# A change to a kernel

A Trainium2 kernel in raw Bass. Each change is traced through the code before it is run; then its result is given, and at the end why.

## The inputs

From the reference program:

~~~python
kernel_name = 'mk_adaln_d1_jaxref_r4_08cac4'
~~~

The reference program's inputs, by name, type and shape:

~~~text
L0_attn_X: float32 [2, 2048, 512]
L0_attn_S_n: float32 [2, 512]
L0_attn_W_Q: float32 [512, 512]
L0_attn_hh_b: float32 [512]
L0_attn_gn_weight: float32 [512]
L0_attn_gn_bias: float32 [512]
L0_ffn_lut: float32 [16]
L0_ffn_gate_idx: int32 [1376, 512]
L0_ffn_up_idx: int32 [1376, 512]
L0_ffn_down_idx: int32 [512, 1376]
L0_c: float32 [2, 512]
L0_wmod: float32 [512, 3072]
~~~

## The kernel

This version passes the check below. Parts that the changes do not touch are left out, as marked.

~~~python
from contextlib import ExitStack, contextmanager
import numpy as np
import concourse.bass as bass
from concourse import mybir
F32 = mybir.dt.float32
F16 = mybir.dt.float16
I32 = mybir.dt.int32
ALU = mybir.AluOpType
ACT = mybir.ActivationFunctionType
AX = mybir.AxisListType.X
RMAX = bass.bass_isa.ReduceOp.max
P = 128
BATCH, T, C = 2, 2048, 512
BLK = 512
A = BLK // P
K = C // P
NB = T // BLK
F = 1376
J = -(-F // P)
F_LAST = F - (J - 1) * P
GRP, GSZ = 32, 16
ROPE = 64
S = 2
G = BATCH * NB // S
LUT = 16
# ... lines 26 to 28 left out
SA, CA, GA, SB, CB, GB = range(6)
NCH = 3 * J
AHEAD = 4
SUMMED = AHEAD * NB + 6
# ... lines 33 to 35 left out
class Steps:
    def __init__(self, eng, sem):
        self.eng, self.sem, self.base, self.n = eng, sem, 0, 0
    def mark(self, ins):
        ins.then_inc(self.sem, 1)
        self.n += 1
    def wait(self):
        self.eng.wait_ge(self.sem, self.base + self.n)
# ... lines 44 to 54 left out
def reach(eng, sem, value):
    if not isinstance(value, int) or value > 0:
        eng.wait_ge(sem, value)
def build(nc, x, wq, hh_b, gn_w, gn_b, lut, idx, c_t, wmod, cos, sin, out):
    x2_dram = nc.dram_tensor("x2_dram", (BATCH, NB, P, A * C), F32, kind="Internal").ap()
    bias_dram = nc.dram_tensor("bias_dram", (BATCH, P, K * C), F32, kind="Internal").ap()
    x_toks = x.rearrange("b (m a p) n -> b m p a n", p=P, a=A)
    x2_rows = x2_dram.rearrange("b m p (q n) -> b m p q n", q=A)
    out_rows = out.rearrange("b (m p q) n -> b m p q n", p=P, q=A)
    with ExitStack() as ctx:
        def sb(name, shape, dt):
            return ctx.enter_context(nc.sbuf_tensor(name, shape, dt))
        def sem(name):
            return ctx.enter_context(nc.semaphore(name))
        w_all = sb("w_all", [P, 2 * NCH * BLK], F16)
        W = [w_all[:, h * NCH * BLK:(h + 1) * NCH * BLK] for h in range(2)]
        MOD_AT = (0, 8, NCH, 16, NCH + 16, NCH + 24)
        DIAG_AT = 24
        mod_w = [w_all[:, at * BLK:at * BLK + 2 * K * C].bitcast(F32).rearrange("p (k n) -> p k n", k=K)
                 for at in MOD_AT]
        diag = w_all[:, DIAG_AT * BLK:DIAG_AT * BLK + V * P].rearrange("p (v n) -> p v n", v=V)
        hid = [sb(f"hid{h}", [P, J * S * BLK], F16) for h in range(2)]
        h2 = [sb(f"h2_{h}", [P, S, K, BLK], F16) for h in range(2)]
        work = sb("work", [P, 2 * A * C], F32)
        H = work[:, 0:A * C].rearrange("p (a n) -> p a n", a=A)
        hq_all = work[:, A * C:2 * A * C].bitcast(F16)
        hq = [hq_all[:, h * K * BLK:(h + 1) * K * BLK].rearrange("p (k n) -> p k n", k=K) for h in range(2)]
        R = [sb(f"R{i}", [P, A * C], F32) for i in range(2)]
        xa = sb("xa", [P, A, C], F32)
        h32 = sb("h32", [P, 2, BLK], F32)
        sq = sb("sq", [P, 2, BLK], F32)
        WQ = [sb(f"WQ{h}", [P, K, C], F16) for h in range(2)]
        cosT = sb("cosT", [P, T // P * (ROPE // 2)], F32)
        sinT = sb("sinT", [P, T // P * (ROPE // 2)], F32)
        hhS = sb("hhS", [P, C], F32)
        gaB = sb("gaB", [P, BATCH, C], F32)
        gbB = sb("gbB", [P, BATCH, C], F32)
        sg = sb("sg", [P, S, BLK], F32)
        ident = sb("ident", [P, P], F32)
        vec = sb("vec", [P, 5, K, BATCH], F32)
        gnw = sb("gnw", [P, K], F32)
        gnb = sb("gnb", [P, K], F32)
        cT = sb("cT", [P, K, BATCH], F32)
        lutS = sb("lutS", [P, LUT], F32)
        lutH = sb("lutH", [P, 2, LUT], F32)
        lut16 = sb("lut16", [P, LUT], F16)
        lutQ = sb("lutQ", [P, 2, LUT // 2], F32)
        esel = sb("esel", [P, P // 2], F32)
        shift = sb("shift", [P, 1], F32)
# ... lines 104 to 110 stand in the diff
        ps = ctx.enter_context(nc.psum_tensor("ps", [P, 8 * BLK], F32))
        def bank(i):
            return ps[:, i * BLK:(i + 1) * BLK]
        GU, TB, QY = (0, 1, 2, 3), (4, 5), (6, 7)
        def part(t, i):
            return t[:, i * BLK:(i + 1) * BLK]
        onehot = [hid[i][:, 0:LUT * BLK].rearrange("p (v h n) -> p v h n", v=V, h=2) for i in range(2)]
        idx_sum = [hid[i][:, LUT * BLK:(LUT + 4) * BLK].bitcast(I32).rearrange("p (h n) -> p h n", h=2)
# ... lines 119 to 124 stand in the diff
        pairs = [[part(work, g) for g in range(8)], [part(R[g // 4], g % 4) for g in range(8)]]
        (c_wqmax, c_wqall, c_sq, c_isq, c_s, c_is, c_sh, c_kappa, c_kappa2, c_e, c_tmp) = \
            (col[:, i:i + 1] for i in range(11))
        def idx_loaded(w, par):
            if isinstance(w, int) and w < SUMMED:
                return 16 * (w - par) + 32
            return 8 * (w - par) + 16 + 8 * SUMMED
        x_in = sem("x_in"); x_in_h = sem("x_in_h"); rows_in = [sem("rows_in0"), sem("rows_in1")]
# ... lines 133 to 139 stand in the diff
        vec_ready = sem("vec_ready"); row_ready = sem("row_ready")
        wq_max = sem("wq_max"); wq_ready = sem("wq_ready")
        ln_stats = sem("ln_stats"); xn_ready = sem("xn_ready"); xt_ready = sem("xt_ready")
        h32_ready = sem("h32_ready"); hi_ready = sem("hi_ready"); lo_ready = sem("lo_ready")
        q_ready = sem("q_ready"); q_taken = sem("q_taken"); pre_tanh = sem("pre_tanh"); tanh_ready = sem("tanh_ready")
        centered = sem("centered"); squared = sem("squared"); sq_summed = sem("sq_summed")
        g_ready = sem("g_ready"); gt_ready = sem("gt_ready"); x2_ready = sem("x2_ready")
        lut_split = sem("lut_split"); esel_ready = sem("esel_ready"); diag_ready = sem("diag_ready")
        idx_used = sem("idx_used"); idx16_ready = sem("idx16_ready")
        onehot_ready = sem("onehot_ready"); w_sum = sem("w_sum")
        bias_rows_ready = sem("bias_rows_ready"); bias_out = sem("bias_out"); rows_added = [sem("rows_added0"), sem("rows_added1")]
        bit_ready = sem("bit_ready"); w_hi = sem("w_hi"); pool_pairs = sem("pool_pairs")
        pairs_ready = sem("pairs_ready"); w_built = sem("w_built")
        gu_ready = sem("gu_ready"); silu_ready = sem("silu_ready"); hd_ready = sem("hd_ready")
        hid_hi_ready = sem("hid_hi_ready"); hid_ready = sem("hid_ready")
        y_ready = sem("y_ready"); o_ready = sem("o_ready")
        block = ctx.enter_context(nc.Block())
        SELECT_AFTER = [u * 7 // 4 for u in range(NCH - SUMMED)]
        LN_A = [0, 1, 2, 3, 8, 9, 10, 11]
        LN_B = [4, 5, 6, 7, 12, 13, 14, 15]
        R_A = [0, 1, 2, 3, 6, 7, 8, 9]
# ... lines 161 to 169 stand in the diff
                    for d in range(2):
                        sp.dma_start(idx_sum[par][d * HALF:(d + 1) * HALF],
                                     idx[w].rearrange("(h p) n -> p h n", h=2)).then_inc(idx_in[par], 16)
                else:
                    reach(sp, idx_used, w - 1 - SUMMED)
                    sp.dma_start(idx_sel[par], idx[w] if isinstance(w, int) else
                                 idx[bass.ds(w, 1)].squeeze(0)).then_inc(idx_in[par], 16)
            def load_rows(r, src):
                sp.dma_start(R[r].rearrange("p (q n) -> p q n", q=A), src).then_inc(rows_in[r], 16)
# ... lines 179 to 182 left out
            sp.dma_start(cT[:], c_t).then_inc(const_in, 16)
            sp.dma_start(lutS[:], lut.partition_broadcast(P)).then_inc(const_in, 16)
            sp.dma_start(hhS[:], hh_b.partition_broadcast(P)).then_inc(const_in, 16)
            sp.dma_start(gnw[:], gn_w).then_inc(const_in, 16)
            sp.dma_start(gnb[:], gn_b).then_inc(const_in, 16)
            wq_f32 = hid[0][:, 0:2 * K * C].bitcast(F32).rearrange("p (k n) -> p k n", k=K)
            mod_v = wmod.rearrange("(k p) (s n) -> s p k n", p=P, s=6)
            def load_mod(s):
                sp.dma_start(mod_w[s], mod_v[s]).then_inc(mod_in[s], 16)
            load_mod(SA)
            sp.dma_start(wq_f32, wq.rearrange("(k p) n -> p k n", p=P)).then_inc(wq_in, 16)
            load_mod(CA)
            load_x(x_toks[0, 0], 0)
            load_idx(0, 0)
            load_idx(1, 1)
            load_mod(GA)
            sp.dma_start(cosT[:], cos).then_inc(rope_in, 16)
            sp.dma_start(sinT[:], sin).then_inc(rope_in, 16)
            load_rows(0, rows_of_block(0, 0))
            for s in (SB, CB, GB):
                load_mod(s)
            for w in range(2, AHEAD):
                load_idx(w, w % 2)
            def store_bias(b):
                sp.wait_ge(bias_rows_ready, b + 1)
                sp.dma_start(bias_dram[b], bias_rows[b]).then_inc(bias_out, 16)
            for q in range(NB):
                if q == 0:
                    store_bias(0)
                if q + 1 < NB:
                    load_x(x_toks[0, q + 1], q + 1)
# ... lines 214 to 239 stand in the diff
                for par in range(2):
                    load_idx(2 * i + par, par)
            load_idx(NCH - 1, 0)
            def load_ffn_block(blk):
                load_x(x2_rows[blk // NB, blk % NB], LN_B[blk])
            def out_rows_of(g, s, first):
                blk = g * S + s
                with sp.Fori(first, first + A // 2) as q:
                    sp.wait_ge(o_ready, blk * A + q + 1)
                    sp.dma_start(out_rows[blk // NB, blk % NB, :, bass.ds(q, 1), :].squeeze(1),
                                 R[R_D[blk] % 2][:, bass.ds(q * C, C)]).then_inc(y_out[R_D[blk] % 2], 16)
            def down_io(g):
                for s in range(S):
# ... lines 253 to 255 left out
                    if g == 0 and s == 1:
                        load_x(x_toks[1, 0], LN_A[NB])
# ... lines 258 to 260 left out
            def load_down_rows(g, s):
                blk = g * S + s
                if g >= 2:
                    sp.wait_ge(y_out[R_D[blk] % 2], 16 * A * (blk // 2))
                load_rows(R_D[blk] % 2, x2_rows[blk // NB, blk % NB])
            for g in range(G):
                if g == 0:
                    sp.wait_ge(w_built, NCH)
                    load_ffn_block(S)
                if g == 1:
                    for q in range(NB):
                        n = NB + q
                        if q == 0:
                            sp.wait_ge(y_out[R_A[n] % 2], 16 * A)
                            load_rows(R_A[n] % 2, rows_of_block(1, 0))
                        if q + 1 < NB:
                            load_x(x_toks[1, q + 1], LN_A[n] + 1)
                            if q == 0:
                                sp.wait_ge(y_out[R_A[n + 1] % 2], 16 * A)
                            reach(sp, x2_out, 16 * n)
                            load_rows(R_A[n + 1] % 2, rows_of_block(1, q + 1))
                        sp.wait_ge(x2_ready, K * (n + 1))
                        sp.dma_start(x2_of_block(1, q), R[R_A[n] % 2].rearrange("p (q n) -> p q n", q=A)) \
                          .then_inc(x2_out, 16)
                    sp.wait_ge(x2_out, 16 * BATCH * NB)
# ... lines 286 to 289 left out
            for r in range(2):
                sp.wait_ge(y_out[r], 16 * A * BATCH * NB // 2)
        @block.gpsimd
        def _(pool):
# ... lines 294 to 298 left out
            nc.gpsimd.tensor_tensor(esel[:], ident[:, 0:HALF], ident[:, HALF:P], ALU.add).then_inc(esel_ready, 1)
            pool.wait_ge(esel_ready, 1)
            pool.wait_ge(lut_split, 1)
            for h in range(2):
                for v_ in range(V):
                    ins = nc.gpsimd.tensor_scalar(diag[:, v_, h * HALF:(h + 1) * HALF], esel[:],
                                                  lutQ[:, h, v_:v_ + 1], None, ALU.mult)
# ... lines 306 to 313 stand in the diff
                pool.wait_ge(bit_ready, w - SUMMED + 1)
                pool.wait_ge(w_built, w - 1)
                for g in range(POOL_PAIRS):
                    ins = nc.gpsimd.tensor_scalar(pairs[par][g], bit[par], lutD[:, g:g + 1],
                                                  lutS[:, 2 * g:2 * g + 1], ALU.mult, ALU.add)
                ins.then_inc(pool_pairs, 1)
            def table_lo(w, par):
                pool.wait_ge(w_hi, w - SUMMED + 1)
                hi, lo = (W[h][:, bass.ds(w * BLK, BLK)] for h in range(2))
                nc.gpsimd.tensor_tensor(lo, pairs[par][0], hi, ALU.subtract).then_inc(w_built, 1)
            def add_bias_rows(n, b):
                r = R_A[n] % 2
                pool.wait_ge(rows_in[r], 16 * (R_A[n] // 2 + 1))
                pool.wait_ge(bias_out, 16 * (b + 1))
                nc.gpsimd.dma_start(R[r][:], bias_dram[b], accum_op=ALU.add).then_inc(rows_added[r], 16)
            split_lo(0, hq[0], hq[1])
            for q in range(NB - 1):
# ... lines 331 to 338 stand in the diff
                at = u * BLK
                pool.wait_ge(hid_hi_ready, u + 1)
                nc.gpsimd.tensor_tensor(hid[1][:, at:at + BLK], hd[:, u % S], hid[0][:, at:at + BLK],
                                        ALU.subtract).then_inc(hid_ready, 1)
                if u in SELECT_AFTER and w + 1 < NCH:
# ... lines 344 to 347 left out
            for g in range(G):
                if g == 1:
                    split_lo(LN_A[NB], hq[0], hq[1])
                    for n in range(NB, 2 * NB):
                        add_bias_rows(n, 1)
                        if n + 1 < 2 * NB:
                            split_lo(LN_A[n + 1], hq[0], hq[1])
                if g + 1 < G:
                    for s in range(S):
                        split_lo(LN_B[(g + 1) * S + s], h2[0][:, s], h2[1][:, s])
# ... lines 358 to 363 stand in the diff
                                               bias=ls[:, 3, a:a + 1], scale=ls[:, 2, a:a + 1])
                ins.then_inc(xn_ready, 1)
            def affine(m, scale, shift, b, dest, dest_free, banks=TB, halves=(0, 1)):
                for k2 in (2 * h for h in halves):
                    for k in (k2, k2 + 1):
                        act.wait_ge(xt_ready, K * m + k + 1)
                        reach(act, lo_ready, K * m + max(k - 1, 0))
                        nc.scalar.activation(h32[:, k % 2], bank(banks[k % len(banks)]), ACT.Identity,
                                             bias=vec[:, shift, k, b:b + 1], scale=vec[:, scale, k, b:b + 1]) \
                          .then_inc(h32_ready, 1)
                    for k in (k2, k2 + 1):
                        act.wait_ge(h32_ready, K * m + k + 1)
                        if k == 0:
                            dest_free()
                        nc.scalar.activation(dest[:, k], h32[:, k % 2], ACT.Copy).then_inc(hi_ready, 1)
            def tanh(n, a):
                act.wait_ge(pre_tanh, A * n + a + 1)
                nc.scalar.activation(H[:, a], H[:, a], ACT.Tanh, scale=c_isq).then_inc(tanh_ready, 1)
            def square(n, a):
                act.wait_ge(centered, A * n + a + 1)
                reach(act, sq_summed, A * n + max(a - 1, 0))
                nc.scalar.activation(sq[:, a % 2], H[:, a], ACT.Square).then_inc(squared, 1)
            def silu(g, j, s):
                u = (g * J + j) * S + s
                act.wait_ge(gu_ready, u + 1)
                reach(act, hd_ready, u - 1)
                nc.scalar.activation(sg[:, s], bank(GU[2 * s]), ACT.Silu, scale=c_is).then_inc(silu_ready, 1)
            def silu_last(g, s):
                u = (g * J + J - 1) * S + s
                act.wait_ge(gu_ready, u + 1)
                reach(act, hd_ready, u - 1 + s)
                y = s * HALF
                nc.scalar.activation(sg[HALF:P, s], bank(GU[2 * s])[0:HALF], ACT.Silu, scale=c_is[HALF:P])
                nc.scalar.activation(sg[y + Q4:y + 2 * Q4, 0], bank(GU[1])[y:y + Q4], ACT.Silu,
# ... lines 398 to 403 left out
            def half_idx(w, par):
                reach(act, onehot_ready, w - 1)
                act.wait_ge(idx_in[par], (w - par) * 16 + 32)
                nc.scalar.activation(idx16[par], idx_sum[par], ACT.Identity, bias=shift[:]).then_inc(idx16_ready, 1)
            def summed_out(w, par):
                act.wait_ge(w_sum, w + 1)
                for half in range(2):
                    rows = slice(half * HALF, (half + 1) * HALF)
                    for h in range(2):
                        ins = nc.scalar.activation(W[h][rows, bass.ds(w * BLK, BLK)],
                                                   bank(GU[2 * par + half])[h * HALF:(h + 1) * HALF], ACT.Copy)
                ins.then_inc(w_built, 1)
            def pair_tables(w, par):
                act.wait_ge(bit_ready, w - SUMMED + 1)
# ... lines 418 to 424 left out
            def make_bias(b):
                for k in range(K):
                    ins = nc.scalar.activation(bias_rows[b][:, k * C:(k + 1) * C], gaB[:, b], ACT.Copy,
# ... lines 428 to 430 left out
            half_idx(0, 0)
            half_idx(1, 1)
            norm(0)
            act.wait_ge(vec_ready, 1)
            affine(0, CA, SA, 0, hq[0], lambda: None)
            act.wait_ge(row_ready, 1)
            make_bias(0)
            half_idx(2, 0)
            def attn_block(q, last):
                w = AHEAD * q
                tanh(q, 0)
                half_idx(w + 3, 1)
                tanh(q, 1); square(q, 0); tanh(q, 2); square(q, 1)
                if not last:
                    norm(q + 1)
                tanh(q, 3)
                summed_out(w, 0)
                square(q, 2); square(q, 3)
                if not last:
                    half_idx(w + 4, 0)
                summed_out(w + 1, 1)
                if not last:
                    affine(q + 1, CA, SA, 0, hq[0], lambda: act.wait_ge(q_ready, A * q + A))
                    half_idx(w + 5, 1)
# ... lines 455 to 484 stand in the diff
            for u in range(S * J):
                hid_hi(0, u // S, u % S)
                if u + 1 < S * (J - 1):
                    silu(0, (u + 1) // S, (u + 1) % S)
                elif u + 1 < S * J:
# ... lines 490 to 493 left out
            def gate_units(g, first, end):
                with act.Fori(first, end) as j:
# ... lines 496 to 502 left out
            for g in range(G):
                if g == 1:
                    norm(LN_A[NB])
                    gate_units(g, 0, 1)
                    affine(LN_A[NB], CA, SA, 1, hq[0], lambda: None)
# ... lines 508 to 512 left out
                    def attn_block(q, last):
                        n, m = NB + q, LN_A[NB] + q
                        tanh(n, 0); tanh(n, 1); square(n, 0); tanh(n, 2); square(n, 1)
                        if not last:
                            norm(m + 1)
# ... lines 518 to 520 left out
                        attn_unit_silu(q, 1)
                        for h in range(2):
                            if not last:
                                affine(m + 1, CA, SA, 1, hq[0], lambda: act.wait_ge(q_ready, A * n + A), halves=(h,))
                            if h == 0:
                                square(n, 3)
                        attn_unit_hi(q, 0); attn_unit_hi(q, 1)
                        for i in range(2, 2 * S):
                            attn_unit_silu(q, i); attn_unit_hi(q, i)
                    with act.Fori(0, NB - 1) as q:
                        attn_block(q, False)
                    attn_block(NB - 1, True)
                    gate_units_last(g)
                if g > 1:
                    gate_units(g, 0, J - 1)
                    gate_units_last(g)
                if g + 1 < G:
                    for s in range(S):
                        blk = (g + 1) * S + s
                        norm(LN_B[blk])
                        affine(LN_B[blk], CB, SB, blk // NB, h2[0][:, s], lambda: None, GU)
        @block.vector
        def _(dve):
# ... lines 544 to 548 left out
            def rsqrt(x_, t_, y_, masks_par=None):
                steps.mark(v.tensor_scalar(y_.bitcast(I32), x_.bitcast(I32), -0.5, RSQRT_SEED, ALU.mult, ALU.add))
                for i in range(9):
                    if masks_par is not None and i < V:
                        entry_mask(masks_par, i)
                    steps.wait()
                    if i % 3 == 0:
                        ins = v.tensor_tensor(t_, y_, y_, ALU.mult)
                    elif i % 3 == 1:
                        ins = v.scalar_tensor_tensor(t_, t_, -0.5, x_, ALU.mult, ALU.mult)
                    else:
# ... lines 560 to 566 stand in the diff
                else:
                    dve.wait_ge(x_in_h, 16)
                for a in range(A):
                    ins = v.bn_stats(st[:, a], x_[:, a])
                step(ins)
                alone()
# ... lines 573 to 581 stand in the diff
                reach(dve, pre_tanh, A * n + a)
                dve.wait_ge(q_ready, A * n + a + 1)
                Q = bank(QY[a % 2])
                half = ROPE // 2
                at = (q * A + a) * half
                cs, sn = cosT[:, bass.ds(at, half)], sinT[:, bass.ds(at, half)]
# ... lines 588 to 590 left out
                both = lambda t: t.unsqueeze(1).broadcast_to((P, 2, half))
                v.tensor_tensor(rot2, Qr, both(cs), ALU.mult)
                step(v.tensor_tensor(tmp2, Qr, both(sn), ALU.mult))
                v.tensor_tensor(rot2[:, 0], rot2[:, 0], tmp2[:, 1], ALU.subtract)
                step(v.tensor_tensor(rot2[:, 1], rot2[:, 1], tmp2[:, 0], ALU.add))
                v.scalar_tensor_tensor(H[:, a, ROPE:], Q[:, ROPE:], 0.0, hhS[:, ROPE:], ALU.max, ALU.add) \
                 .then_inc(q_taken, 1)
                v.scalar_tensor_tensor(H[:, a, 0:ROPE], gs2[:, 0:ROPE], 0.0, hhS[:, 0:ROPE],
                                       ALU.max, ALU.add).then_inc(pre_tanh, 1)
            def center(n, a):
                dve.wait_ge(tanh_ready, A * n + a + 1)
                Hg = H[:, a].rearrange("p (g e) -> p g e", e=GSZ)
                sums = gs[:, 0, a * GRP:(a + 1) * GRP]
                step(v.tensor_reduce(sums, Hg, axis=AX, op=ALU.add))
                v.scalar_tensor_tensor(Hg, sums.unsqueeze(2).broadcast_to((P, GRP, GSZ)), -1.0 / GSZ, Hg,
                                       ALU.mult, ALU.add) \
                 .then_inc(centered, 1)
            def sum_squares(n, a):
                dve.wait_ge(squared, A * n + a + 1)
                v.tensor_reduce(gs[:, 1, a * GRP:(a + 1) * GRP], sq[:, a % 2].rearrange("p (g e) -> p g e", e=GSZ),
                                axis=AX, op=ALU.add).then_inc(sq_summed, 1)
            def group_scale(n, b, masks_par=None):
                dve.wait_ge(sq_summed, A * n + A)
                step(v.tensor_scalar(gs[:, 1], gs[:, 1], 1.0 / GSZ, EPS, ALU.mult, ALU.add))
                rsqrt(gs[:, 1], gs[:, 2], gs[:, 3], masks_par)
                r = gs[:, 3].rearrange("p (a g) -> p a g", a=A)
                ga = vec[:, GA, :, b].unsqueeze(2).broadcast_to((P, A, GRP))
                step(v.tensor_tensor(r, r, ga, ALU.mult))
# ... lines 619 to 630 stand in the diff
                for v_ in range(V):
                    entry_mask(par, v_)
            def masks_free(w):
                reach(dve, w_sum, w - 1)
                dve.wait_ge(idx16_ready, w + 1)
            def entry_mask(par, v_):
                ins = v.tensor_scalar(onehot[par][:, v_], idx16[par], float(v_), None, ALU.is_equal)
                if v_ == V - 1:
                    ins.then_inc(onehot_ready, 1)
            def low_bit(w, par):
                dve.wait_ge(idx_in[par], idx_loaded(w, par))
                v.tensor_scalar(bit[par], idx_sel[par], 1, None, ALU.bitwise_and).then_inc(bit_ready, 1)
            def build_chunk(w, par, more=True):
                for i in range(3):
                    ins = v.tensor_scalar(mask[i], idx_sel[par], 2 << i, None, ALU.bitwise_and)
                ins.then_inc(idx_used, 1)
                if more:
                    low_bit(w + 1, 1 - par)
                dve.wait_ge(idx_used, w - SUMMED + 1)
                dve.wait_ge(pairs_ready, w - SUMMED + 1)
                dve.wait_ge(pool_pairs, w - SUMMED + 1)
# ... lines 652 to 657 left out
                v.tensor_scalar(W[0][:, bass.ds(w * BLK, BLK)], g[0], 1.0, None, ALU.mult).then_inc(w_hi, 1)
            def hidden(g, j, s):
                u = (g * J + j) * S + s
                reach(dve, hid_ready, u - 1)
                dve.wait_ge(silu_ready, u + 1)
                v.scalar_tensor_tensor(hd[:, s], bank(GU[2 * s + 1]), c_kappa, sg[:, s], ALU.mult, ALU.mult) \
                 .then_inc(hd_ready, 1)
            def hidden_last(g, s):
                u = (g * J + J - 1) * S + s
                reach(dve, hid_ready, u - 1)
                dve.wait_ge(silu_ready, u + 1)
                y = s * HALF + Q4
                v.scalar_tensor_tensor(hd[HALF:P, s], bank(GU[2 * s])[HALF:P], c_kappa[HALF:P], sg[HALF:P, s],
                                       ALU.mult, ALU.mult)
                v.scalar_tensor_tensor(hd[Q4:HALF, s], bank(GU[1])[y:y + Q4], c_kappa[y:y + Q4], sg[y:y + Q4, 0],
                                       ALU.mult, ALU.mult).then_inc(hd_ready, 1)
# ... lines 674 to 678 left out
            def down_out(g, s, q, b, par):
# ... lines 680 to 684 left out
                v.tensor_tensor(Rq, hd[:, par], Rq, ALU.add).then_inc(o_ready, 1)
# ... lines 686 to 740 left out
            v.tensor_scalar(vec[:, CA], vps[:, CA], 1.0, None, ALU.add).then_inc(vec_ready, 1)
            dve.wait_ge(rope_in, 32)
            def gates_of_attn():
# ... lines 744 to 747 left out
                for b in range(BATCH):
                    dve.wait_ge(row_mm, b + 1)
                    step(gate_of(gaB[:, b], bank(GU[b]), hd[:, 0], hd[:, 1]))
                    ins = v.memset(col[:, 14:15], 0.0)
                ins.then_inc(row_ready, 1)
            masks(0, 0)
            gates_of_attn()
            def scales_of_ffn():
                dve.wait_ge(vec_mm, 3)
                v.tensor_copy(vec[:, SB], vps[:, SB])
                v.tensor_scalar(vec[:, CB], vps[:, CB], 1.0, None, ALU.add).then_inc(vec_ready, 1)
            def attn_block(q, half, last):
                w = AHEAD * q
                masks(w + 1, 1)
                rope_relu(q, q, 0); rope_relu(q, q, 1); center(q, 0); rope_relu(q, q, 2); center(q, 1)
                if not last:
                    stats(q + 1)
                rope_relu(q, q, 3)
                sum_squares(q, 0); center(q, 2); sum_squares(q, 1); center(q, 3)
                if not last:
                    masks(w + 2, 0)
                sum_squares(q, 2); sum_squares(q, 3)
                if last:
                    group_scale(q, 0)
                    masks(w + 2, 0)
                else:
                    masks_free(w + 3)
                    group_scale(q, 0, 1)
# ... lines 776 to 795 stand in the diff
            low_bit(SUMMED, SUMMED % 2)
            w = SUMMED
            for u in range(S * J):
                if u < S * (J - 1):
                    hidden(0, u // S, u % S)
# ... lines 801 to 818 left out
            for g in range(G):
                b = g * S // NB
                if g == 1:
                    stats(LN_A[NB])
# ... lines 823 to 827 left out
                    def attn_block(q, half, last):
                        n, m = NB + q, LN_A[NB] + q
                        rope_relu(n, q, 0); rope_relu(n, q, 1); center(n, 0); rope_relu(n, q, 2); center(n, 1)
                        if not last:
                            stats(m + 1)
# ... lines 833 to 840 left out
                        residual(n, half)
# ... lines 842 to 848 left out
                for s in range(S):
                    blk, nxt = g * S + s, (g + 1) * S + s
                    if g + 1 < G:
                        stats(LN_B[nxt])
                    dve.wait_ge(hid_ready, (g + 1) * J * S)
                    dve.wait_ge(rows_in[R_D[blk] % 2], 16 * (R_D[blk] // 2 + 1))
                    with steps.loop(0, A // 2, 2) as i:
                        for par in range(2):
# ... lines 857 to 865 stand in the diff
                    if k >= len(banks):
                        pe.wait_ge(h32_ready, K * m + k - 1)
                    for a in range(A):
                        ins = nc.tensor.transpose(bank(banks[k % len(banks)])[:, a * P:(a + 1) * P],
                                                  x_[:, a, k * P:(k + 1) * P], ident[:])
                    ins.then_inc(xt_ready, 1)
            def project(n, m, y_before):
                pe.wait_ge(lo_ready, K * (m + 1))
                reach(pe, o_ready, y_before)
                for a in range(A):
                    reach(pe, q_taken, A * n + max(a - 1, 0))
                    for k in range(K):
                        for i, (wp, hp) in enumerate(SPLIT):
                            ins = nc.tensor.matmul(bank(QY[a % 2]), hq[hp][:, k, a * P:(a + 1) * P], WQ[wp][:, k],
                                                   start=(k == 0 and i == 0), stop=(k == K - 1 and i == 2))
                    ins.then_inc(q_ready, 1)
            def transpose_g(n, m):
                pe.wait_ge(g_ready, n + 1)
                pe.wait_ge(h32_ready, K * (m + 1))
                for k in range(K):
                    if k >= 2:
                        pe.wait_ge(x2_ready, K * n + k - 1)
                    for a in range(A):
                        ins = nc.tensor.transpose(bank(TB[k % 2])[:, a * P:(a + 1) * P],
                                                  H[:, a, k * P:(k + 1) * P], ident[:])
                    ins.then_inc(gt_ready, 1)
            def sum_chunk(w, par, first=False):
                pe.wait_ge(onehot_ready, w + 1)
                reach(pe, w_built, w if first else w - 1)
                for half in range(2):
                    for v_ in range(V):
                        ins = nc.tensor.matmul(bank(GU[2 * par + half]), diag[:, v_], onehot[par][:, v_, half],
                                               start=v_ == 0, stop=v_ == V - 1)
                ins.then_inc(w_sum, 1)
# ... lines 900 to 940 left out
            def mod_vec(sections, to=QY[1]):
                if sections[0] == SB:
                    pe.wait_ge(q_taken, A * (NB - 1))
                for s in sections:
                    pe.wait_ge(mod_in[s], 16)
                    for kb in range(K):
                        at = (s * K + kb) * BATCH
                        for k in range(K):
                            ins = nc.tensor.matmul(bank(to)[:, at:at + BATCH], mod_w[s][:, k, kb * P:(kb + 1) * P],
                                                   cT[:, k], start=k == 0, stop=k == K - 1)
                ins.then_inc(vec_mm, 1)
            def mod_row(s, banks):
                if banks is QY:
                    pe.wait_ge(q_taken, A * NB)
                pe.wait_ge(mod_in[s], 16)
                for b in range(BATCH):
                    for k in range(K):
                        ins = nc.tensor.matmul(bank(banks[b]), cT[:, k, b:b + 1].broadcast_to((P, P)),
# ... lines 959 to 968 left out
            def attn_block(q, last=False, scales=False):
                w = AHEAD * q
                project(q, q, 0)
                sum_chunk(w, 0, True)
                sum_chunk(w + 1, 1)
                if last:
                    mod_row(GB, QY)
                    transpose_g(q, q)
                else:
                    transpose_x(q + 1, q)
# ... lines 979 to 986 stand in the diff
                attn_block(q)
            attn_block(NB - 2, scales=True)
# ... lines 989 to 1001 stand in the diff
                    for s in range(S):
                        pe.wait_ge(lo_ready, K * (LN_B[s] + 1))
                        gate_up(g, 0, s)
                    with pe.Fori(1, J - 1) as j:
                        pe.wait_ge(w_built, 2 * j + 2)
# ... lines 1007 to 1011 left out
                else:
                    pe.wait_ge(lo_ready, K * (LN_B[S * g + 1] + 1))
                if g == 1:
# ... lines 1015 to 1019 left out
                    def attn_block(q, last):
# ... lines 1021 to 1024 left out
                        if not last:
# ... lines 1026 to 1028 left out
                        transpose_g(n, m if last else m + 1)
                    with pe.Fori(0, NB - 1) as q:
# ... lines 1031 to 1048 left out
def chunks(gate_idx, up_idx, down_idx):
    full, half = (J - 1) * P, (J - 1) * P + HALF
# ... lines 1051 to 1081 left out
~~~

## The check

Each version is built for the chip and then run in the instruction-level simulator with its race detector on. The run must end, and the outputs must be finite and agree with the reference within bounds. A version can fail by a data race, a semaphore race, a deadlock, NaN or inf, wrong values, a read of memory that it has not written, or a refusal by the build. The simulator fills memory that was never written with NaN and refuses most reads of bytes that still belong to an earlier tile. The race detector takes semaphore waits and drains, with what follows from them, as order. Queue order serves between TensorE's matmuls and transposes, except in the row-tile case below; on another engine it does not order a compute instruction's write after an earlier compute instruction's read, whatever the distance. It also counts as data races, when nothing orders them, two engines on one PSUM bank and 32-partition quadrant, reads included; two matmuls from different row tiles of one tiling mode into one bank and quadrant; and two Pool instructions in which different Q7 cores both read or both write the same 16 partitions, the cores being counted from each operand's start partition. A wait on an engine's compute instruction covers its earlier compute instructions. Most reads of SBUF or PSUM bytes last written under another tensor's name are refused, padding included.

## Change 1, to the kernel above

~~~diff
--- before.py
+++ after.py
@@ -104,7 +104,7 @@
         lutD = sb("lutD", [P, LUT // 2], F32)
         st = sb("st", [P, A, 6], F32)
         mv = sb("mv", [P, A, 2], F32)
-        ls = sb("ls", [P, 5, A], F32)
+        ln_sb = sb("ln_sb", [P, 2, 4, A], F32)
         gs = sb("gs", [P, 4, A * GRP], F32)
         col = sb("col", [P, 16], F32)
         hd = sb("hd", [P, S, BLK], F32)
@@ -119,6 +119,7 @@
                    for i in range(2)]
         idx16 = [hid[i][:, (LUT + 4) * BLK:(LUT + 6) * BLK].rearrange("p (h n) -> p h n", h=2) for i in range(2)]
         bias_rows = [h2[b].rearrange("p s k n -> p (s k n)").bitcast(F32) for b in range(BATCH)]
+        xb = R[0].rearrange("p (a n) -> p a n", a=A)
         idx_sel = [h32[:, i].bitcast(I32) for i in range(2)]
         bit = [sq[:, i].bitcast(I32) for i in range(2)]
         mask = [xa[:, i].bitcast(I32) for i in range(3)]
@@ -133,7 +134,7 @@
         wq_in = sem("wq_in"); const_in = sem("const_in"); rope_in = sem("rope_in")
         mod_in = [sem(f"mod_in{s}") for s in range(6)]
         idx_in = [sem("idx_in0"), sem("idx_in1")]
-        x2_out = sem("x2_out"); x2_rest = sem("x2_rest"); y_out = [sem("y_out0"), sem("y_out1")]
+        x2_out = sem("x2_out"); x2_next = sem("x2_next"); x2_rest = sem("x2_rest"); y_out = [sem("y_out0"), sem("y_out1")]
         id_zero = sem("id_zero"); id_ready = sem("id_ready"); wq_all = sem("wq_all")
         dstep = sem("dstep")
         silu_c = sem("silu_c"); vec_mm = sem("vec_mm"); row_mm = sem("row_mm")
@@ -161,9 +162,14 @@
         R_D = [4, 5, 10, 11, 12, 13, 14, 15]
         @block.sync
         def _(sp):
-            def load_x(src, m, tile=xa):
-                reach(sp, xt_ready, K * m if tile is xa else 0)
-                sp.dma_start(tile[:], src).then_inc(x_in if tile is xa else x_in_h, 16)
+            def load_x(src, m):
+                reach(sp, xt_ready, K * m)
+                sp.dma_start(xa[:], src).then_inc(x_in, 16)
+            def load_early_rows():
+                sp.wait_ge(xt_ready, K * NB)
+                sp.wait_ge(x2_out, 16 * (NB - 1))
+                sp.dma_start(xa[:, 0:A - 1], x2_rows[0, 0][:, 0:A - 1]).then_inc(x_in, 16)
+                sp.dma_start(xb[:, 0:A - 1], x2_rows[0, 1][:, 0:A - 1]).then_inc(x_in_h, 16)
             def load_idx(w, par):
                 if isinstance(w, int) and w < SUMMED:
                     reach(sp, idx16_ready, w - 1)
@@ -214,26 +220,27 @@
                     reach(sp, x2_out, 16 * q)
                     load_rows((q + 1) % 2, rows_of_block(0, q + 1))
                 last = q == NB - 1
+                if last:
+                    store_bias(1)
+                    load_early_rows()
                 for w in range(AHEAD * (q + 1), AHEAD * (q + 2) - last):
                     load_idx(w, w % 2)
-                if last:
-                    store_bias(1)
                 if not last:
                     sp.wait_ge(x2_ready, K * (q + 1))
                     sp.dma_start(x2_of_block(0, q), R[q % 2].rearrange("p (q n) -> p q n", q=A)).then_inc(x2_out, 16)
                 else:
                     for k in range(K):
                         sp.wait_ge(x2_ready, K * q + k + 1)
-                        sp.dma_start(x2_rows[0, k][:, q], R[q % 2][:, k * C:(k + 1) * C]) \
-                          .then_inc(x2_rest if k else x2_out, 16)
+                        src, done = ((xa[:, A - 1], x2_out), (xb[:, A - 1], x2_next))[k] if k < 2 else \
+                            (R[q % 2][:, k * C:(k + 1) * C], x2_rest)
+                        sp.dma_start(x2_rows[0, k][:, q], src).then_inc(done, 16)
+            for w in range(AHEAD * (NB + 1) - 1, SUMMED):
+                load_idx(w, w % 2)
             sp.wait_ge(x2_out, 16 * NB)
-            load_x(x2_rows[0, 0], LN_B[0])
-            load_idx(AHEAD * (NB + 1) - 1, 1)
-            sp.wait_ge(x2_rest, 16 * (K - 1))
-            load_x(x2_rows[0, 1], LN_B[1], H)
-            for w in range(AHEAD * (NB + 1), SUMMED):
-                load_idx(w, w % 2)
+            sp.wait_ge(x2_next, 16)
+            sp.wait_ge(x2_rest, 16 * (K - 2))
             sp.wait_ge(lo_ready, K * (LN_B[1] + 1))
+            sp.wait_ge(idx16_ready, SUMMED)
             for w in (SUMMED, SUMMED + 1):
                 load_idx(w, w % 2)
             with sp.Fori(SUMMED // 2 + 1, NCH // 2) as i:
@@ -306,8 +313,12 @@
             ins.then_inc(diag_ready, 1)
             pool.wait_ge(wq_max, 1)
             nc.gpsimd.partition_all_reduce(c_wqall, c_wqmax, P, RMAX).then_inc(wq_all, 1)
-            def split_lo(m, hi, lo):
-                for k in range(K):
+            def half_idx(w, par):
+                reach(pool, onehot_ready, w - 1)
+                pool.wait_ge(idx_in[par], (w - par) * 16 + 32)
+                nc.gpsimd.tensor_scalar(idx16[par], idx_sum[par], shift[:], None, ALU.add).then_inc(idx16_ready, 1)
+            def split_lo(m, hi, lo, halves=(0, 1)):
+                for k in (2 * h + i for h in halves for i in range(2)):
                     pool.wait_ge(hi_ready, K * m + k + 1)
                     nc.gpsimd.tensor_tensor(lo[:, k], h32[:, k % 2], hi[:, k], ALU.subtract).then_inc(lo_ready, 1)
             def some_pairs(w, par):
@@ -331,8 +342,17 @@
                 add_bias_rows(q, 0)
                 split_lo(q + 1, hq[0], hq[1])
             add_bias_rows(NB - 1, 0)
+            w = AHEAD * NB
+            half_idx(w + 1, 1)
+            half_idx(w + 2, 0)
             split_lo(LN_B[0], h2[0][:, 0], h2[1][:, 0])
-            split_lo(LN_B[1], h2[0][:, 1], h2[1][:, 1])
+            half_idx(w + 3, 1)
+            half_idx(w + 4, 0)
+            split_lo(LN_B[1], h2[0][:, 1], h2[1][:, 1], (0,))
+            half_idx(w + 5, 1)
+            split_lo(LN_B[1], h2[0][:, 1], h2[1][:, 1], (1,))
+            pool.wait_ge(gt_ready, K * NB)
+            pool.wait_ge(x2_rest, 16 * (K - 2))
             some_pairs(SUMMED, SUMMED % 2)
             w = SUMMED
             for u in range(S * J):
@@ -358,6 +378,7 @@
         @block.scalar
         def _(act):
             def norm(m, x_=xa):
+                ls = ln_sb[:, m % 2]
                 act.wait_ge(ln_stats, m + 1)
                 for a in range(A):
                     ins = nc.scalar.activation(x_[:, a], x_[:, a], ACT.Identity,
@@ -455,30 +476,32 @@
                 else:
                     half_idx(w + 4, 0)
                 summed_out(w + 2, 0)
-                if last:
-                    half_idx(w + 5, 1)
-                summed_out(w + 3, 1)
-                half_idx(w + 6, 0)
+                if not last:
+                    summed_out(w + 3, 1)
+                    half_idx(w + 6, 0)
             with act.Fori(0, NB - 1) as q:
                 attn_block(q, False)
             make_bias(1)
             attn_block(NB - 1, True)
             act.wait_ge(bias_out, 16 * BATCH)
             w = AHEAD * NB
-            half_idx(w + 3, 1)
+            act.wait_ge(x2_out, 16 * NB)
+            norm(LN_B[0])
+            summed_out(w - 1, 1)
+            act.wait_ge(vec_ready, 2)
+            affine(LN_B[0], CB, SB, 0, h2[0][:, 0], lambda: None, halves=(0,))
+            act.wait_ge(x2_next, 16)
+            norm(LN_B[1], xb)
             summed_out(w, 0)
-            half_idx(w + 4, 0)
+            affine(LN_B[0], CB, SB, 0, h2[0][:, 0], lambda: None, halves=(1,))
             summed_out(w + 1, 1)
-            half_idx(w + 5, 1)
-            act.wait_ge(vec_ready, 2)
+            affine(LN_B[1], CB, SB, 0, h2[0][:, 1], lambda: None, halves=(0,))
             summed_out(w + 2, 0)
-            norm(LN_B[0])
-            affine(LN_B[0], CB, SB, 0, h2[0][:, 0], lambda: None)
-            norm(LN_B[1], H)
-            for h in range(2):
-                affine(LN_B[1], CB, SB, 0, h2[0][:, 1], lambda: None, halves=(h,))
-                summed_out(w + 3 + h, 1 - h)
-            summed_out(w + 5, 1)
+            affine(LN_B[1], CB, SB, 0, h2[0][:, 1], lambda: None, halves=(1,))
+            for i in range(3, 6):
+                summed_out(w + i, i % 2)
+            act.wait_ge(gt_ready, K * NB)
+            act.wait_ge(x2_rest, 16 * (K - 2))
             silu(0, 0, 0)
             pair_tables(SUMMED, SUMMED % 2)
             w = SUMMED + 1
@@ -560,7 +583,7 @@
                         ins = v.scalar_tensor_tensor(y_, t_, 1.5, y_, ALU.add, ALU.mult)
                     steps.mark(ins)
                 steps.wait()
-            def stats(m, x_=xa):
+            def stats(m, x_=xa, masks_par=None):
                 if x_ is xa:
                     late = not isinstance(m, int) or m > LN_B[1]
                     dve.wait_ge(x_in, 16 * m + (0 if late else 16))
@@ -573,9 +596,10 @@
                 for a in range(A):
                     ins = v.bn_aggr(mv[:, a], st[:, a])
                 step(ins)
-                reach(dve, xn_ready, m)
+                ls = ln_sb[:, m % 2]
+                reach(dve, xn_ready, m - 1)
                 step(v.tensor_scalar(ls[:, 0], mv[:, :, 1], EPS, None, ALU.add))
-                rsqrt(ls[:, 0], ls[:, 1], ls[:, 2])
+                rsqrt(ls[:, 0], ls[:, 1], ls[:, 2], masks_par)
                 v.scalar_tensor_tensor(ls[:, 3], mv[:, :, 0], -1.0, ls[:, 2], ALU.mult, ALU.mult) \
                  .then_inc(ln_stats, 1)
             def rope_relu(n, q, a):
@@ -619,12 +643,12 @@
                 Hg = H.rearrange("p a (g e) -> p (a g) e", e=GSZ)
                 v.tensor_tensor(Hg, Hg, gs[:, 3].unsqueeze(2).broadcast_to((P, A * GRP, GSZ)), ALU.mult) \
                  .then_inc(g_ready, 1)
-            def residual(n, r):
+            def residual(n, r, to=()):
                 dve.wait_ge(rows_added[r], 16 * (n // 2 + 1))
                 for k in range(K):
                     Rk = R[r][:, k * C:(k + 1) * C]
                     dve.wait_ge(gt_ready, K * n + k + 1)
-                    v.scalar_tensor_tensor(Rk, bank(TB[k % 2]), gnw[:, k:k + 1], Rk, ALU.mult, ALU.add) \
+                    v.scalar_tensor_tensor(to[k] if k < len(to) else Rk, bank(TB[k % 2]), gnw[:, k:k + 1], Rk, ALU.mult, ALU.add) \
                      .then_inc(x2_ready, 1)
             def masks(w, par):
                 masks_free(w)
@@ -776,20 +800,20 @@
                     masks(w + 4, 0)
                 if q == NB - 2:
                     scales_of_ffn()
-                residual(q, half)
                 if last:
-                    masks(w + 3, 1)
-                    masks(w + 4, 0)
+                    dve.wait_ge(xt_ready, K * NB)
+                    dve.wait_ge(x2_out, 16 * (NB - 1))
+                residual(q, half, (xa[:, A - 1], xb[:, A - 1]) if last else ())
             for q in range(NB):
                 attn_block(q, q % 2, q == NB - 1)
             w = AHEAD * NB
-            masks(w + 1, 1)
-            masks(w + 2, 0)
-            stats(LN_B[0])
-            masks(w + 3, 1)
-            stats(LN_B[1], H)
-            masks(w + 4, 0)
-            masks(w + 5, 1)
+            dve.wait_ge(x2_ready, K * NB)
+            masks_free(w - 1)
+            stats(LN_B[0], xa, 1)
+            masks_free(w)
+            stats(LN_B[1], xb, 0)
+            for i in range(1, 6):
+                masks(w + i, i % 2)
             for b in range(BATCH):
                 dve.wait_ge(row_mm, BATCH + b + 1)
                 step(gate_of(gbB[:, b], bank(QY[b]), hd[:, 0], hd[:, 1]))
@@ -857,9 +881,9 @@
                             down_out(g, s, 2 * i + par, b, par)
         @block.tensor
         def _(pe):
-            def transpose_x(m, a_blocks, x_=xa, banks=TB):
+            def transpose_x(m, a_blocks, x_=xa, banks=TB, halves=(0, 1)):
                 pe.wait_ge(xn_ready, m + 1)
-                for k in range(K):
+                for k in (2 * h + i for h in halves for i in range(2)):
                     if k == 0:
                         reach(pe, h32_ready, K * m)
                         reach(pe, x2_ready, K * a_blocks)
@@ -979,8 +1003,8 @@
                 sum_chunk(w + 2, 0)
                 if scales:
                     mod_vec((SB, CB))
-                sum_chunk(w + 3, 1)
                 if not last:
+                    sum_chunk(w + 3, 1)
                     transpose_g(q, q + 1)
             pe.wait_ge(row_ready, 1)
             with pe.Fori(0, NB - 2) as q:
@@ -989,13 +1013,16 @@
             pe.wait_ge(vec_ready, 2)
             attn_block(NB - 1, last=True)
             w = AHEAD * NB
-            for i in range(3):
+            sum_chunk(w - 1, 1)
+            transpose_x(LN_B[0], NB, halves=(0,))
+            sum_chunk(w, 0)
+            transpose_x(LN_B[0], NB, halves=(1,))
+            sum_chunk(w + 1, 1)
+            transpose_x(LN_B[1], NB, xb, halves=(0,))
+            sum_chunk(w + 2, 0)
+            transpose_x(LN_B[1], NB, xb, halves=(1,))
+            for i in range(3, 6):
                 sum_chunk(w + i, i % 2)
-            transpose_x(LN_B[0], NB)
-            sum_chunk(w + 3, 1)
-            transpose_x(LN_B[1], NB, H)
-            sum_chunk(w + 4, 0)
-            sum_chunk(w + 5, 1)
             pe.wait_ge(w_built, SUMMED)
             for g in range(G):
                 if g == 0:
~~~

### Trace

1. Hunks in order.
 - `ls` becomes `ln_sb [P,2,4,A]`, a two-slot LN scratch indexed by `m % 2`.
 - `xb` is a view of R[0].
 - New semaphore `x2_next`.
 - SP: `load_x` simplified; `load_early_rows` loads three of the four q slices of xa and xb; `store_bias(1)` and the idx loads are reordered; the last x2 stores come from xa, xb and R.
 - Pool: its own `half_idx`, adding to `idx16_ready`; `split_lo` by halves; two new waits before `some_pairs`.
 - ScalarE: half_idx 17 to 21 removed; norm, affine and summed_out interleaved.
 - VectorE: stats can emit masks; residual can write xa and xb; masks reordered.
 - TensorE: `transpose_x` by halves, interleaved with `sum_chunk`.

2. Constants: K=4, A=4, NB=4, J=11, NCH=33, SUMMED=4*4+6=22. LN_B[0]=4, LN_B[1]=5. R[q%2] gives R[1] for q=3 and R[0] for q=2.

3. Scratch size: `ls` held 5*4*4 = 80 bytes per partition; `ln_sb` holds 2*4*4*4 = 128. Uses are rows 0 to 3, so four rows suffice. Reuse: `reach(dve, xn_ready, m - 1)` means norm(m-2) is done before slot m%2 is written. That closes the write after read.

4. `ln_sb[:, m % 2]` also runs with `m = q+1` from `act.Fori(0, NB - 1)`, so the index can be a register expression. Other printed places use `bass.ds(...)` for such an index. Whether a bare expression index is accepted rests on the builder. No printed line refutes it, so it stays a minor risk.

5. Early loads: does xa receive data while still read? `sp.wait_ge(xt_ready, K * NB)` waits for 16 transposes, covering the reads of block 3. xb is R[0]; `sp.wait_ge(x2_out, 16 * (NB - 1))` = 48 covers the stores of q=0,1,2, so R[0] has been read out. The DRAM slices read, q index 0 to 2, were written by those same three stores. VectorE repeats both waits before residual writes `xa[:, A - 1]` and `xb[:, A - 1]`. The DMA and VectorE slices are disjoint. Closed.

6. In-place norm against the store: the store of `xa[:, A - 1]` adds to x2_out; ScalarE waits `x2_out, 16 * NB` = 64 before norm(4), and `x2_next` 16 before norm(5, xb). Stats(4) waits x_in 16*4+16 = 80, the fifth load, and `x2_ready` 16 for VectorE's own slice. Stats(5, xb) waits `x_in_h` 16. Closed.

7. Deadlock walk. SP, last trip: load_idx(16) needs idx16_ready 15, load_idx(17) needs 16, load_idx(18) needs 17. ScalarE supplies number 17 by half_idx(16,0), which needs onehot_ready 15, that is masks(14), issued before the last residual. Then SP stores. PE: sum_chunk(15) needs mask 15, from stats(4), which needs no x2 store of q=3. norm(4) needs the store, which SP reaches. Pool half_idx(18) needs mask 16, from stats(5); half_idx(20) needs mask 18, which needs w_sum 17, sum_chunk(16), placed after only the first half of transposes of block 4. half_idx(21) needs mask 19 and w_sum 18, sum_chunk(17), before the block 5 transposes. The loop closes without a cycle.

8. Who increments `idx16_ready`? ScalarE's last trip, w=12: half_idx(15,1), then after square(3,3) and summed_out(13,1), `half_idx(w + 4, 0)`, which is w=16 and the 17th increment. Pool then issues `half_idx(w + 1, 1)` with w=16, that is chunk 17, intended as the 18th. Is Pool's increment ordered after ScalarE's 17th?

9. Pool's waits for chunk 17: `reach(pool, onehot_ready, w - 1)` = 16, masks 0 to 15; and `idx_in[1]` at (17-1)*16+32 = 288.
 - The load of chunk 17 on SP follows `reach(sp, idx16_ready, w - 1)` = 16, which covers chunks 0 to 15 only.
 - Mask 15 comes from `masks_free(w - 1)` with w=16: `w_sum` 14 and `idx16_ready` 16; then stats(4, xa, 1).
 - Stats(4) waits x_in 80, whose DMA is issued before SP's load_idx(16), so it does not pass the wait for 17.
 - `x2_ready` 16 follows residual: rows_added, gt_ready, g_ready, sq_summed. The last ScalarE instruction in that chain is square(3,3), which precedes half_idx(16).
 - w_sum 14 is sum_chunk(13), needing w_built 12, summed_out(11). That also precedes.
 - xn_ready 3 is older still.
 - Pool's earlier add_bias_rows(3) depends on rows_in and bias_out; bias_out comes from make_bias(1), before the last trip.
 No printed link passes through half_idx(16).

10. Could queue order supply it? The two increments are on different engines. The Trainium skill's overview says engines run in parallel and synchronise only through semaphores. ScalarE's half_idx(16) also waits onehot_ready 15 and idx_in[0] 288.

11. What does it break? With idx16_ready at 16, Pool's chunk 17 can lift it to 17.
 - `masks_free(16)` waits `idx16_ready` 17 and would then read idx16[0] before ScalarE writes chunk 16.
 - SP's load_idx(18) waits for 17 and would overwrite idx_sum[0] while half_idx(16) may still read it.
 So a wait for 17 can be met by two different increments. In the kernel before the change all of these increments came from ScalarE, whose waits were met in order.

12. Later counts 18 to 22 all come from Pool alone, so only the hand-over from ScalarE to Pool is exposed.

13. Remaining places. `h32` and `sq` hold idx_sel and bit: SP waits lo_ready 24 before loading chunk 22 into h32, so split_lo's reads are done; the new `idx16_ready` 22 wait is added too. Work and R as pairs: ScalarE and Pool now wait gt_ready 16 and x2_rest 32 (two stores, k=2 and 3); the store of xb is covered for Pool by its hi_ready chain after norm(5). Pool's half_idx operands are SBUF only, with a `[P,1]` fp32 scalar, which is legal. Transposes by halves: k=2 still waits h32_ready K*m+1, after affine's first half. These close.

14. Weighing: step 11's unordered increments hold on every schedule as a missing order, even where the usual timing gives correct values. The data overlap on idx16 and idx_sum follows from that same false wait. A refusal over the symbolic index in step 4 would come earlier but is unsupported. The forecast is a semaphore race on `idx16_ready`.

Verdict before the run: it fails with a semaphore race (chance of passing: 17 in 100).

### Result

The version failed with a semaphore race.

~~~text
SemaphoreRace: Pool (I-657) increments semaphore 151:idx16_ready from 17 to 18 and is not ordered after SP (I-146)'s wait for it >= 17, which can be met by Activation (I-1243) (incremented it to 17) and also by this update: on hardware the wait may pass after either.
~~~

## Trying a fix

Steps 8 to 11 found it: Activation (I-1243) makes idx16_ready 17 with chunk 16, Pool (I-657) makes it 18 with chunk 17, and SP (I-146) is the wait of `load_idx(18)`. Pool must wait for 17 before its first `half_idx`, which orders every later increment.

~~~diff
--- before.py
+++ after.py
@@ -344,4 +344,5 @@
             add_bias_rows(NB - 1, 0)
             w = AHEAD * NB
+            pool.wait_ge(idx16_ready, w + 1)
             half_idx(w + 1, 1)
             half_idx(w + 2, 0)
~~~

With w = 16 the new wait needs 17, all from ScalarE, so Pool's increments 18 to 22 follow the ones that SP and VectorE count. ScalarE's `half_idx(16)` needs mask 14 and the load of chunk 16, and neither needs Pool's chunk 17, so no cycle appears. The remaining risk is a second fault in the reordered tail, such as the reuse of `xa`, `R[0]` or `work`, that the first error hid. Chance of passing: 77 in 100.

The patched version passed the check.

The run confirms that Pool's wait for 17 removes the reported race and that the first error hid no second fault that the check finds; the patched version was not run on a chip. It cures the fault: the new increments now follow all of ScalarE's, and the change stays whole. It gives up the chance for Pool to convert chunk 17 before ScalarE has finished chunk 16.

## Why change 1 failed

The deciding rule is the semaphore's: an increment that a wait for at least a count did not count is safe when it is ordered after that wait, or after the increments that the wait counted. Pool's first increment had neither order. Before the change all of these increments came from one engine, so no other engine's update could stand in for one of them.

On a chip the results could be wrong: after a false count, chunk 18's load may overwrite `idx_sum[0]` before ScalarE reads it, and VectorE may read `idx16[0]` too early (not run).

The trace in hindsight. The trace's forecast was right. Steps 8 and 9 decided it, and step 11 names the SP wait.

Step 12 is false where it says that "only the hand-over from ScalarE to Pool is exposed". In step 11's own swapped order Pool supplies 17, and 18 can then come from ScalarE's chunk 16 or from Pool's chunk 18, whose load and mask 16 can pass on Pool's 17. So the waits for 18 in `load_idx(19)` and `masks_free(17)` are exposed too, although chunk 17, which they guard, is converted in either case. Pool's one wait for 17 closes these as well, since ScalarE then has no increment left to add.

Step 4 leaned on the builder; the build accepted the index, and the patched version passed the comparison of values with it. One link in step 9 is false: `add_bias_rows(NB - 1, 0)` has b = 0, so it waits for `bias_out` 16, the store of make_bias(0), not make_bias(1); that is older still, so the conclusion stands. In step 5, `xt_ready` 16 counts 16 groups of four transposes, not 16 transposes.

To carry over. When part of a series of increments moves to a second engine on the same semaphore, check for each wait on it that every increment which the wait does not count is ordered after that wait, or after the increments that it counts; otherwise make the new engine wait for the old engine's last count, or split the semaphore and rebase the later waits.
